# A change to a kernel

A Trainium2 kernel in raw Bass. Each change is traced through the code before it is run; then its result is given, and at the end why.

## The inputs

From the reference program:

~~~python
kernel_name = 'mk_macaron_d1_jaxref_r4_18c11b'
_drawn_inputs = setup_inputs
def setup_inputs(seed: int=0):
    np.random.seed(seed)
    _w = jnp.asarray
    def _L0_attn_setup():
        import jax, jax.numpy as jnp
        import numpy as np
        import math
        E, N, K, R = (256, 16, 4, 64)
        B, L = (2, 512)
        key = jax.random.key(seed)
        ks = jax.random.split(key, 8)
        gn = lambda k, sh, sc: jax.random.normal(k, sh, dtype=jnp.float32) * sc
        W_z = gn(ks[0], (E, E), E ** (-0.5))
        W_params = gn(ks[1], (R + 2 * N, E), E ** (-0.5))
        conv_w = gn(ks[2], (E, 1, K), 0.5)
        dt_std = R ** (-0.5) * 0.1
        W_dt = jax.random.uniform(ks[3], (E, R), jnp.float32, -dt_std, dt_std)
        b_dt = jnp.full((E,), math.log(math.expm1(0.001)), dtype=jnp.float32)
        A_log = jnp.tile(jnp.log(jnp.arange(1, N + 1, dtype=jnp.float32))[None, :], (E, 1))
        D = jnp.ones((E,), dtype=jnp.float32)
        W_out = gn(ks[4], (E, E), E ** (-0.5))
        x = jax.random.normal(ks[5], (B, L, E), dtype=jnp.float32)
        return dict(x=x, W_z=W_z, W_params=W_params, conv_w=conv_w, W_dt=W_dt, b_dt=b_dt, A_log=A_log, D=D, W_out=W_out)
    _L0_attn_in = _L0_attn_setup()
    def _L0_ffn_setup():
        import jax, jax.numpy as jnp
        import numpy as np
        DIM = 256
        HIDDEN = 768
        SCALE = 1.0 / 127.0
        def _dequant(w_int, dtype):
            return w_int.astype(dtype) * jnp.asarray(SCALE, dtype)
        key = jax.random.key(seed)
        k_x, k_g, k_u, k_d = jax.random.split(key, 4)
        x = jax.random.normal(k_x, (4, 512, DIM), dtype=jnp.float32)
        w_gate = jax.random.randint(k_g, (HIDDEN, DIM), -127, 128, dtype=jnp.int32)
        w_up = jax.random.randint(k_u, (HIDDEN, DIM), -127, 128, dtype=jnp.int32)
        w_down = jax.random.randint(k_d, (DIM, HIDDEN), -127, 128, dtype=jnp.int32)
        return {'x': x, 'w_gate': w_gate, 'w_up': w_up, 'w_down': w_down}
    _L0_ffn_in = _L0_ffn_setup()
    _d = {'L0_attn_x': _L0_attn_in['x'], 'L0_attn_W_z': _L0_attn_in['W_z'], 'L0_attn_W_params': _L0_attn_in['W_params'], 'L0_attn_conv_w': _L0_attn_in['conv_w'], 'L0_attn_W_dt': _L0_attn_in['W_dt'], 'L0_attn_b_dt': _L0_attn_in['b_dt'], 'L0_attn_A_log': _L0_attn_in['A_log'], 'L0_attn_D': _L0_attn_in['D'], 'L0_attn_W_out': _L0_attn_in['W_out'], 'L0_ffn_w_gate': _L0_ffn_in['w_gate'], 'L0_ffn_w_up': _L0_ffn_in['w_up'], 'L0_ffn_w_down': _L0_ffn_in['w_down']}
    _x0 = _d['L0_attn_x']
    _d['L0_attn_x'] = jax.random.normal(jax.random.fold_in(jax.random.key(seed), 1), (16, 1024, 256), dtype=_x0.dtype)
    del _x0
    return _d
def setup_inputs(seed=0):
    import zlib
    import numpy as np
    out = dict(_drawn_inputs(seed))
    spreads = {'L0_attn_b_dt': (-6.907255172729492, 0.6), 'L0_attn_D': (1.0, 0.6)}
    factors = {'L0_attn_W_z': 8.0,
     'L0_attn_W_params': 8.0,
     'L0_attn_conv_w': 8.0,
     'L0_attn_W_dt': 8.0,
     'L0_attn_A_log': 8.0,
     'L0_attn_W_out': 8.0}
    for name, (base, spread) in spreads.items():
        noise = np.random.default_rng([zlib.crc32(name.encode()), seed]).standard_normal(out[name].shape)
        drawn = base * np.exp(spread * noise) if base else spread * noise
        out[name] = jnp.asarray(drawn.astype(out[name].dtype))
    for name, factor in factors.items():
        out[name] = (out[name] * factor).astype(out[name].dtype)
    return out
~~~

## The kernel

This version passes the check below. Parts that the changes do not touch are left out, as marked.

~~~python
from contextlib import ExitStack
import numpy as np
import concourse.bass as bass
from concourse import mybir
ALU = mybir.AluOpType
ACT = mybir.ActivationFunctionType
AX_X = mybir.AxisListType.X
F32 = mybir.dt.float32
F32R = mybir.dt.float32r
F16 = mybir.dt.float16
I32 = mybir.dt.int32
P = 128
B, L, E = 16, 1024, 256
HID = 768
N, KW, R = 16, 4, 64
EH = E // P
CH = 512
NC = L // CH
TJ = CH // P
HM = HID // P
AHEAD, DECAYS = 2, 4
HIDS = 3
TANHS = 4
BANKS = 6
EPS = 1e-5
A_MIN = 1e-5
XS = 1024.0
Q = 127.0
GATE_HALF = 0.5 / (XS * Q)
H_SCALE = 0.25 / (XS * Q) ** 2
OUT_SCALE = 1.0 / Q
C_ROW, CD_ROW = 64, 96
PROWS = CD_ROW + N
LOOP_FROM, LOOP_TO = 2, 14
AT = {
    "gate": [2], "op": [3, 3.1, 3.2, 3.3], "ra": [4, 4.1, 4.2, 4.3],
    "dn1": [8, 8.1, 15, 15.1], "rs1": [9, 9.1, 16, 16.1], "dn2": [22, 22.1, 29, 29.1], "rs2": [23, 23.1, 30, 30.1],
    "ln3": [6, 12], "lr3": [6, 12], "lx3": [7, 13], "T3": [9, 15], "Te3": [9, 15], "Tl3": [10, 16],
    "ln2": [10, 16.2], "lr2": [10, 16.2], "lx2": [11, 17], "T2": [12, 18], "Te2": [12, 18],
    "ln1": [21, 27], "lr1": [21, 27], "lx1": [22, 28], "T1": [24, 30], "Te1": [24, 30], "Tl1": [25, 31],
    "pm": [19, 19], "pe": [20, 20], "pl": [21],
    "cv": [20, 21, 20, 21], "thcv": [20, 21, 20, 21], "us": [21, 22, 21, 22], "u0": [23],
    "dt": [22, 22, 25.2, 25.2], "da": [22, 22, 25.2, 25.2], "dl": [23, 23, 26.2, 26.2], "dp": [24, 24, 27.2, 27.2],
    "df": [25, 25, 28.2, 28.2], "dt0": [28.5], "rm": [25, 25, 26, 26], "ai": [26, 26, 27, 27],
    "z": [4, 5, 4, 5], "thz": [4, 5, 4, 5], "zs": [5, 6, 5, 6],
    "gu1": [0, 7], "gu2": [14, 21], "st": [35, 35], "ld": [17, 17], "d": [34, 34],
    "bc": [.9] * 16, "cm": [1.9], "ex": [-.1],
}
PACE = {"gu1": 1, "gu2": 1}
LAGS = {"th": .1, "sh": 1, "hi": 2, "lo": 2.1}
def steps(b):
    ssm, ffn1, ffn2, ln1 = 0 <= b < B, 0 <= b + 1 < B, 0 <= b - 1 < B, 1 <= b + 2 < B
    out = []
    def put(name, i, *ev):
        out.append((AT[name][i], len(out), ev))
    def rows(f, bt):
        for c in range(NC):
            for kind in ("ln", "lr", "lx", "T", "Te") + (("Tl",) if f != 2 else ()):
                put(f"{kind}{f}", c, kind, f, bt, c)
    def hidden(f, bt):
        for c in range(NC):
            for m in range(HM):
                q = AT[f"gu{f}"][c] + m * PACE[f"gu{f}"]
                for lag, ev in ((0, ("gu",)), (LAGS["th"], ("th", "gu")), (LAGS["sh"], ("sh",)), (LAGS["hi"], ("hi",)),
                                (LAGS["lo"], ("lo",))):
                    out.append((q + lag, len(out), ev + (f, bt, c, m)))
    def down(f, bt):
        for c in range(NC):
            for jp in range(2):
                put(f"dn{f}", 2 * c + jp, "dn", f, bt, c, jp)
                put(f"rs{f}", 2 * c + jp, "rs", f, bt, c, jp)
# ... lines 72 to 96 left out
    if ffn1:
# ... lines 98 to 101 left out
            put("pm", c, "pm", b + 1, c)
            put("pe", c, "pe", b + 1, c)
        put("pl", 0, "pl", b + 1)
        for h in range(EH):
            for c in range(NC):
                i = EH * h + c
                put("cv", i, "cv", b + 1, h, c)
                put("thcv", i, "th", "cv", b + 1, h, c)
                put("us", i, "us", b + 1, h, c)
                for kind in ("dt", "da", "dl", "dp", "df", "rm", "ai"):
                    put(kind, i, kind, b + 1, h, c)
            put("d", h, "d", b + 1, h)
        put("u0", 0, "u0", b + 1)
        put("dt0", 0, "dt0", b + 1)
    if ln1:
        for c in range(NC):
            put("ld", c, "ld", b + 2, c)
        rows(1, b + 2)
    first = []
# ... lines 121 to 124 left out
class Counts:
# ... lines 126 to 161 left out
        one, two = self.total[LOOP_FROM - 1], self.total[LOOP_FROM + 1]
# ... lines 163 to 166 left out
    def jobs(ev):
        kind = ev[0]
        if kind == "gu":
            return [ev + ("gate",), ev + ("up",)]
        if kind == "T":
            return [ev + (h,) for h in range(EH)]
        return [ev] if kind in ("dn", "op", "z", "pm", "cv", "dt", "rm") else []
    @staticmethod
    def increments(ev):
        kind = ev[0]
        if kind == "ln":
            return [("stats", 1), ("meanvar", 1)]
        if kind == "Te":
            return [("xhi", EH)] if ev[1] != 2 else []
        if kind == "cm":
            return [("weighted", 1), ("summed", 1)]
        one = {"bc": "c_spread", "gate": "gated", "pe": "c_high", "u0": "u_first", "dt0": "dt_first", "ai": "acc_begun",
               "d": "du", "da": "sp_exp", "dl": "sp_ln", "dp": "sp_sum", "df": "sp_added", "th": "tanh", "hi": "hi",
               "lo": "lo", "lr": "rstd", "lx": "normed", "ex": "decay", "scan": "scanned"}
        if kind in one:
            return [(one[kind], {"gate": EH, "da": 2, "dp": 3, "lr": 4}.get(kind, 1))]
        if kind in ("ld", "st"):
            return [(f"{kind}{ev[2]}", 16)]
        return []
def macaron_kernel(nc, x, W_z, W_params, conv_w, W_dt, b_dt, A_log, D, W_out, w_gate, w_up, w_down, out):
    K = Counts()
    with ExitStack() as ctx:
        def sb(name, shape, dt=F32):
            return ctx.enter_context(nc.sbuf_tensor(name, shape, dt))
        def sem(name):
            return ctx.enter_context(nc.semaphore(name))
# ... lines 198 to 208 left out
        tanh = sb("tanh", [P, TANHS, CH])
# ... lines 210 to 212 left out
        zs = sb("zs", [P, EH, L])
        u = [sb(f"u{i}", [P, EH, 2 + L]) for i in range(2)]
        du = sb("du", [P, EH, L])
        dt = [sb(f"dt{i}", [P, EH, 1 + L]) for i in range(2)]
        params = sb("params", [P, L])
        c_parts = [sb(f"c_parts{i}", [P, L], F32R) for i in range(2)]
        ring = sb("ring", [P, DECAYS + 4, L])
        decay, g, cg = ring[:, 0:DECAYS, :], ring[:, DECAYS:DECAYS + 2, :], ring[:, DECAYS + 2:DECAYS + 4, :]
        acc = [sb(f"acc{i}", [P, EH, L]) for i in range(2)]
        sp_l = sb("sp_l", [P, 2, CH])
        sp_r = sb("sp_r", [P, 2, CH])
        sp_v = sb("sp_v", [P, CH])
        wg_t = sb("wg_t", [P, EH, HID], F16)
        wu_t = sb("wu_t", [P, EH, HID], F16)
        wd_t = sb("wd_t", [P, HM, E], F16)
        wz_t = sb("wz_t", [P, EH, E])
        wp_t = sb("wp_t", [P, EH, PROWS])
        wdt_t = sb("wdt_t", [R + 1, E])
        wo_t = sb("wo_t", [P, EH, E])
        taps = sb("taps", [P, EH, KW])
        tap_diag = sb("tap_diag", [P, EH, KW, P])
# ... lines 234 to 254 left out
        work = [ctx.enter_context(nc.psum_tensor(f"work{i}", [P, CH], F32)) for i in range(BANKS)]
        c_bank = ctx.enter_context(nc.psum_tensor("c_bank", [P, L], F32))
        ready = [sem(f"bank_ready{i}") for i in range(BANKS)]
        free = [sem(f"bank_free{i}") for i in range(BANKS)]
        S = {s: sem(s) for s in K.slope}
        w_landed, w_set, w_turned, w_kept = sem("w_landed"), sem("w_set"), sem("w_turned"), sem("w_kept")
        s_ident, s_exp, s_set, s_flag, s_fix = sem("s_ident"), sem("s_exp"), sem("s_set"), sem("s_flag"), sem("s_fix")
        def wait(eng, what, step, turn, less=0, apart=False):
            if (what, step) not in K.at:
                return
            s, n = K.at[what, step]
            n -= less
            if what in ("ready", "free"):
                s, slope = (ready if what == "ready" else free)[s], K.bank_slope
            else:
                s, slope = S[s], K.slope[s]
            if turn is not None:
                n = eng.to_reg(turn * slope + n) if apart else turn * slope + n
                if apart:
                    eng.wait_ge(s_set, 1)
            eng.wait_ge(s, n)
        def wait_before(eng, what, step, back, turn):
            before = K.prev[what, step]
            if len(before) >= back:
                wait(eng, what, before[-back], turn)
        def bank(job):
            return work[K.bank[job]]
        def done(job):
            return ready[K.bank[job]]
        def freed(job):
            return free[K.bank[job]]
        def parts(eng, part):
            for b in range(-1, LOOP_FROM):
                part(b, None)
            with eng.Fori(0, (LOOP_TO - LOOP_FROM) // 2) as turn:
                for b in (LOOP_FROM, LOOP_FROM + 1):
                    part(b, turn)
            for b in range(LOOP_TO, B + 1):
                part(b, None)
        def row(b, turn):
            return b if turn is None else turn * 2 + b
# ... lines 296 to 299 left out
        def _(sp):
# ... lines 301 to 315 left out
            def part(b, turn):
                for ev in steps(b):
                    if ev[0] == "ld":
                        _, bt, c = ev
                        wait(sp, "free", ("dn", 1, bt - 1, c, 1), turn)
                        src = x[row(bt, turn)].rearrange("(c j p) e -> c p j e", c=NC, p=P)[c]
                        sp.dma_start(x_in[:, c * TJ:(c + 1) * TJ, :], src).then_inc(S[f"ld{c}"], 16)
                    elif ev[0] == "st":
                        _, bt, c = ev
                        wait(sp, "free", ("dn", 2, bt, c, 1), turn)
                        dst = out[row(bt, turn)].rearrange("(c j p) e -> c p j e", c=NC, p=P)[c]
                        sp.dma_start(dst, x_fin[:, c * TJ:(c + 1) * TJ, :]).then_inc(S[f"st{c}"], 16)
# ... lines 328 to 331 left out
        def _(pe):
# ... lines 333 to 335 left out
            def turn_group(blocks):
                nonlocal n
                if n >= BANKS:
                    pe.wait_ge(w_kept, n - BANKS + 1)
                for i, src in enumerate(blocks):
                    k, m = src.shape
                    last = pe.transpose(work[n % BANKS][0:m, i * P:i * P + k], src, ident[0:k, 0:k])
                last.then_inc(w_turned, 1)
                n += 1
# ... lines 345 to 350 left out
            for w in (st_z, st_o):
                turn_group([w[:, h * E + k * P:h * E + (k + 1) * P] for k in range(EH) for h in range(EH)])
            turn_group([st_p[0:R + 2 * N, k * P:(k + 1) * P] for k in range(EH)])
            turn_group([st_dt[:, h * R:(h + 1) * R] for h in range(EH)])
            pe.wait_ge(s_set, 1)
            turn_group([inv_a_u[:, h, :] for h in range(EH)])
            pe.matmul(c_bank[0:1, 0:EH * N], ones[:], tiny[:].rearrange("p h n -> p (h n)"), start=True,
                      stop=True).then_inc(s_flag, 1)
            pe.wait_ge(w_kept, groups)
            pe.wait_ge(s_flag, 3)
            def part(b, turn):
                def take(job):
                    s, n = K.at["free", job]
                    if n > 1:
                        n -= 1
                        pe.wait_ge(free[s], n if turn is None else turn * K.bank_slope + n)
                    return bank(job)
                for ev in steps(b):
                    kind = ev[0]
# ... lines 370 to 377 left out
                    elif kind == "gu":
                        _, f, bt, c, m = ev
                        wait(pe, "free", ("T", 1 if f == 1 else 3, bt, c, EH - 1), turn)
                        for w, name in ((wg_t, "gate"), (wu_t, "up")):
                            job = ev + (name,)
# ... lines 383 to 399 left out
                    elif kind == "op":
                        _, bt, jp = ev
                        wait(pe, "gated", ("gate", bt), turn)
                        dst = take(ev)
                        for j in range(2):
# ... lines 405 to 417 left out
                    elif kind == "pm":
                        _, bt, c = ev
                        wait(pe, "free", ("T", 2, bt, c, EH - 2), turn)
                        wait(pe, "free", ("T", 2, bt, c, EH - 1), turn)
                        dst = take(ev)
                        for k in range(EH):
# ... lines 424 to 447 left out
                    elif kind == "bc":
# ... lines 449 to 452 left out
                        else:
                            wait(pe, "weighted", ("cm", bt - 1, N - 1, EH - 1), turn)
                        for c in range(NC):
                            last = pe.matmul(c_bank[:, c * CH:(c + 1) * CH], pick[C_ROW:P, s:s + 1].to_broadcast([P - C_ROW, P]),
# ... lines 457 to 460 left out
        def _(act):
            act.wait_ge(w_landed, 16 * 11)
            nc.scalar.activation(a_coef[:], a_coef[:], ACT.Exp).then_inc(s_exp, 1)
            act.wait_ge(w_kept, groups)
            act.wait_ge(s_set, 1)
            def part(b, turn):
                for ev in steps(b):
                    kind = ev[0]
                    if kind == "lx":
                        _, f, bt, c = ev
                        slot = K.at["normed", ev][1] % 2
                        src = {1: x_in, 2: x_mid[bt % 2], 3: x_fin}[f]
                        wait(act, "ready", K.was[ev], turn)
                        wait(act, "rstd", ("lr",) + ev[1:], turn)
                        for j in range(TJ):
                            last = nc.scalar.activation(normed[:, j, :], src[:, c * TJ + j, :], ACT.Identity,
                                                        bias=shift[:, slot, j:j + 1], scale=rstd[:, slot, j:j + 1])
                        last.then_inc(S["normed"], 1)
                    elif kind == "Te":
                        _, f, bt, c = ev
                        for h in range(EH):
                            job = ("T", f, bt, c, h)
                            wait(act, "ready", job, turn)
                            if f == 2:
                                if h == 0:
                                    wait(act, "ready", ("z", bt - 1, EH - 1, NC - 1), turn)
                                nc.scalar.activation(xt[:, h, KW - 1 + c * CH:KW - 1 + (c + 1) * CH], bank(job)[:],
                                                     ACT.Copy).then_inc(freed(job), 1)
                            else:
                                if h == 0:
                                    wait(act, "ready", K.was["T", f, bt, c], turn)
                                nc.scalar.activation(xt_hi[c][:, h, :], bank(job)[:], ACT.Copy, scale=XS).then_inc(S["xhi"], 1)
                    elif kind == "th":
                        job = ev[1:] + (("gate",) if ev[1] == "gu" else ())
                        wait(act, "ready", job, turn)
                        before = K.prev["tanh", ev]
                        if len(before) == TANHS:
                            was = before[0][1:]
                            wait(act, "free", was + ("gate",) if was[0] == "gu" else was, turn)
                        slot = K.at["tanh", ev][1] % TANHS
                        nc.scalar.activation(tanh[:, slot, :], bank(job)[:], ACT.Tanh,
                                             scale=GATE_HALF if ev[1] == "gu" else 0.5).then_inc(S["tanh"], 1)
                    elif kind == "hi":
                        _, f, bt, c, m = ev
                        wait(act, "free", ("gu",) + ev[1:] + ("up",), turn)
                        if m == 0:
                            wait(act, "ready", K.was[ev], turn)
                        slot = K.at["hi", ev][1] % HIDS
                        nc.scalar.activation(hid_hi[:, m, :], hid[:, slot, :], ACT.Copy).then_inc(S["hi"], 1)
                    elif kind == "pe":
                        _, bt, c = ev
                        job = ("pm", bt, c)
                        wait(act, "ready", job, turn)
                        wait(act, "ready", ("rm", bt - 1, EH - 1, c), turn)
                        wait(act, "c_spread", ("bc", bt - 2, N - 1), turn)
                        src, t = bank(job), slice(c * CH, (c + 1) * CH)
                        nc.scalar.activation(params[0:R, t], src[0:R, :], ACT.Copy)
                        nc.scalar.activation(params[CD_ROW:CD_ROW + N, t], src[CD_ROW:CD_ROW + N, :], ACT.Copy)
                        nc.scalar.activation(c_parts[bt % 2][C_ROW:C_ROW + N, t], src[C_ROW:C_ROW + N, :], ACT.Copy)
                        nc.scalar.activation(c_parts[bt % 2][CD_ROW:CD_ROW + N, t], src[CD_ROW:CD_ROW + N, :],
                                             ACT.Copy).then_inc(S["c_high"], 1)
                    elif kind == "da":
                        _, bt, h, c = ev
                        job = ("dt",) + ev[1:]
                        wait(act, "ready", job, turn)
                        wait(act, "scanned", ("scan", bt - 2, N - 1, EH - 1), turn)
                        y = dt[bt % 2][:, h, 1 + c * CH:1 + (c + 1) * CH]
                        nc.scalar.activation(y, bank(job)[:], ACT.Abs).then_inc(S["sp_exp"], 1)
                        wait(act, "sp_added", ("df", bt, h - 1, c) if h else ("df", bt - 1, EH - 1, c), turn)
                        nc.scalar.activation(sp_r[:, c, :], bank(job)[:], ACT.Relu).then_inc(freed(job), 1)
                        wait(act, "sp_exp", ev, turn, less=1)
                        nc.scalar.activation(y, y, ACT.Exp, scale=-1.0).then_inc(S["sp_exp"], 1)
                    elif kind == "dl":
                        _, bt, h, c = ev
                        wait(act, "sp_exp", ("da", bt, h, c), turn)
                        wait(act, "sp_sum", ("dp", bt, h - 1, c) if h else ("dp", bt - 1, EH - 1, c), turn)
                        nc.scalar.activation(sp_l[:, c, :], dt[bt % 2][:, h, 1 + c * CH:1 + (c + 1) * CH], ACT.Ln,
                                             bias=1.0).then_inc(S["sp_ln"], 1)
                    elif kind == "ex":
                        _, bt, s, h = ev
                        if s == 0 and h == 0:
                            wait(act, "dt_first", ("dt0", bt), turn)
                        before = K.prev["decay", ev]
                        if len(before) >= DECAYS:
                            wait(act, "scanned", ("scan",) + before[-DECAYS][1:], turn)
                        slot = K.at["decay", ev][1] % DECAYS
                        nc.scalar.activation(decay[:, slot, :], dt[bt % 2][:, h, 0:L], ACT.Exp,
                                             scale=a_coef[:, h, s:s + 1]).then_inc(S["decay"], 1)
            parts(act, part)
        @block.gpsimd
        def _(pool):
            nc.gpsimd.memset(ident[:], 0.0).then_inc(s_ident, 1)
            pool.wait_ge(s_ident, 1)
            nc.gpsimd.affine_select(out=ident[:], in_=ident[:], compare_op=ALU.not_equal, fill=1.0, base=0,
                                    pattern=[[-1, P]], channel_multiplier=1).then_inc(s_ident, 1)
            pool.wait_ge(w_kept, groups)
            pool.wait_ge(s_set, 1)
            def part(b, turn):
                for ev in steps(b):
                    kind = ev[0]
                    if kind == "lr":
                        _, f, bt, c = ev
                        slot = K.at["rstd", ev][1] // 4 % 2
                        r = rstd[:, slot, :]
                        before = K.prev["rstd", ev]
                        if len(before) >= 2:
                            wait(pool, "normed", ("lx",) + before[-2][1:], turn)
                        wait(pool, "meanvar", ("ln",) + ev[1:], turn)
                        nc.gpsimd.tensor_tensor(r, meanvar[:, slot, :, 1], eps[:], ALU.add).then_inc(S["rstd"], 1)
                        wait(pool, "rstd", ev, turn, less=3)
                        nc.gpsimd.tensor_tensor(r, r, minus_half[:], ALU.pow).then_inc(S["rstd"], 1)
                        wait(pool, "rstd", ev, turn, less=2)
                        nc.gpsimd.tensor_tensor(shift[:, slot, :], meanvar[:, slot, :, 0], r, ALU.mult).then_inc(S["rstd"], 1)
                        wait(pool, "rstd", ev, turn, less=1, apart=True)
                        nc.gpsimd.tensor_scalar(shift[:, slot, :], shift[:, slot, :], -1.0, None, ALU.mult).then_inc(S["rstd"], 1)
                    elif kind == "lo":
                        m = ev[4]
                        wait(pool, "hi", ("hi",) + ev[1:], turn)
                        slot = K.at["lo", ev][1] % HIDS
                        nc.gpsimd.tensor_tensor(hid_lo[:, m, :], hid[:, slot, :], hid_hi[:, m, :],
                                                ALU.subtract).then_inc(S["lo"], 1)
                    elif kind == "dp":
                        _, bt, h, c = ev
                        y = dt[bt % 2][:, h, 1 + c * CH:1 + (c + 1) * CH]
                        wait_before(pool, "sp_sum", ev, 1, turn)
                        wait(pool, "sp_ln", ("dl", bt, h, c), turn, apart=True)
                        nc.gpsimd.tensor_scalar(sp_v[:], y, 1.0, 1.0, ALU.add, ALU.subtract).then_inc(S["sp_sum"], 1)
                        wait(pool, "sp_sum", ev, turn, less=2)
                        nc.gpsimd.tensor_tensor(sp_l[:, c, :], sp_l[:, c, :], sp_v[:], ALU.subtract).then_inc(S["sp_sum"], 1)
                        wait(pool, "sp_sum", ev, turn, less=1)
                        nc.gpsimd.tensor_tensor(y, sp_l[:, c, :], y, ALU.add).then_inc(S["sp_sum"], 1)
                    elif kind == "cm":
                        _, bt, s, h = ev
                        if s == 0 and h == 0:
                            wait(pool, "acc_begun", ("ai", bt, EH - 1, NC - 1), turn)
                        wait(pool, "weighted", ev, turn)
                        wait_before(pool, "summed", ev, 2, turn)
                        slot = K.at["weighted", ev][1] % 2
                        nc.gpsimd.tensor_tensor(acc[bt % 2][:, h, :], acc[bt % 2][:, h, :], cg[:, slot, :],
                                                ALU.add).then_inc(S["summed"], 1)
                    elif kind == "d":
                        _, bt, h = ev
                        if h == 0:
                            wait(pool, "u_first", ("u0", bt), turn)
                        wait(pool, "scanned", ("scan", bt - 1, N - 1, h), turn)
                        nc.gpsimd.tensor_tensor(du[:, h, :], u[bt % 2][:, h, 1:1 + L], u[bt % 2][:, h, 0:L],
                                                ALU.subtract).then_inc(S["du"], 1)
            parts(pool, part)
        @block.vector
        def _(dve):
            own = 0
            def then(ins):
                nonlocal own
                own += 1
                ins.then_inc(w_set, 1)
                dve.wait_ge(w_set, own)
# ... lines 617 to 644 left out
            def keep(copies):
                nonlocal n
                dve.wait_ge(w_turned, n + 1)
                for dst, src in copies(work[n % BANKS]):
                    last = nc.vector.tensor_copy(dst, src)
                last.then_inc(w_kept, 1)
                n += 1
            for w in (wg_t, wu_t):
                for k in range(EH):
                    for m0, m1 in ((0, 4), (4, HM)):
                        keep(lambda ps: [(w[:, k, m0 * P:m1 * P], ps[:, 0:(m1 - m0) * P])])
            for m0 in range(0, HM, 2):
                keep(lambda ps: [(wd_t[:, m0:m0 + 2, :].rearrange("p m e -> p (m e)"), ps[:])])
            for w in (wz_t, wo_t):
                keep(lambda ps: [(w[:].rearrange("p k e -> p (k e)"), ps[:])])
            keep(lambda ps: [(wp_t[:, k, a:a + m], ps[:, k * P + o:k * P + o + m]) for k in range(EH)
                             for a, o, m in ((0, 0, R), (C_ROW, R + N, N), (CD_ROW, R + N, N))])
            keep(lambda ps: [(wdt_t[0:R, :], ps[0:R, 0:E])])
            keep(lambda ps: [(inv_a_t[CD_ROW:CD_ROW + N, :], ps[CD_ROW:CD_ROW + N, 0:E])])
            dve.wait_ge(s_flag, 1)
            nc.vector.tensor_reduce(flag_f[:], c_bank[0:1, 0:EH * N], AX_X, ALU.add).then_inc(s_flag, 1)
            dve.wait_ge(s_flag, 2)
            nc.vector.tensor_copy(flag[:], flag_f[:]).then_inc(s_flag, 1)
            dve.wait_ge(s_flag, 3)
            dve.wait_ge(w_kept, groups)
            n_tiny = dve.value_load(flag[0:1, 0:1])
            def program(with_tiny):
                def part(b, turn):
                    for ev in steps(b):
                        kind = ev[0]
                        if kind == "ln":
                            _, f, bt, c = ev
                            slot = K.at["meanvar", ev][1] % 2
# ... lines 678 to 680 left out
                            elif f == 2:
                                wait(dve, "free", ("dn", 1, bt, c, 1), turn)
                            else:
                                wait(dve, "free", ("op", bt, 2 * c + 1), turn)
                            before = K.prev["meanvar", ev]
                            if len(before) >= 2:
# ... lines 687 to 689 left out
                            last.then_inc(S["stats"], 1)
                            wait(dve, "stats", ev, turn, apart=True)
                            for j in range(TJ):
                                last = nc.vector.bn_aggr(meanvar[:, slot, j, :], stats[:, slot, j, :])
                            last.then_inc(S["meanvar"], 1)
                        elif kind == "Tl":
                            _, f, bt, c = ev
                            for h in range(EH):
# ... lines 698 to 700 left out
                                nc.vector.scalar_tensor_tensor(xt_lo[c][:, h, :], bank(job)[:], XS, xt_hi[c][:, h, :],
                                                               ALU.mult, ALU.subtract).then_inc(freed(job), 1)
                        elif kind == "sh":
                            gu = ("gu",) + ev[1:]
                            wait(dve, "tanh", ("th",) + gu, turn)
                            i = K.at["lo", ("lo",) + ev[1:]][1] % HIDS
                            wait_before(dve, "lo", ("lo",) + ev[1:], HIDS, turn)
                            nc.vector.scalar_tensor_tensor(hid[:, i, :], tanh[:, K.at["tanh", ("th",) + gu][1] % TANHS, :], 1.0,
                                                           bank(gu + ("gate",))[:], ALU.add,
                                                           ALU.mult).then_inc(freed(gu + ("gate",)), 1)
                            wait(dve, "free", gu + ("gate",), turn)
                            wait(dve, "ready", gu + ("up",), turn)
                            nc.vector.scalar_tensor_tensor(hid[:, i, :], hid[:, i, :], H_SCALE, bank(gu + ("up",))[:],
                                                           ALU.mult, ALU.mult).then_inc(freed(gu + ("up",)), 1)
                        elif kind == "rs":
                            _, f, bt, c, jp = ev
# ... lines 717 to 720 left out
                            nc.vector.scalar_tensor_tensor(
                                dst[:, t, :].rearrange("p j e -> p (j e)"), bank(job)[:], OUT_SCALE,
                                src[:, t, :].rearrange("p j e -> p (j e)"), ALU.mult, ALU.add).then_inc(freed(job), 1)
                        elif kind == "ra":
                            _, bt, jp = ev
                            job = ("op", bt, jp)
                            t = slice(2 * jp, 2 * jp + 2)
                            wait(dve, f"st{jp // 2}", ("st", bt - 1, jp // 2), turn)
                            wait(dve, "ready", job, turn)
                            nc.vector.tensor_tensor(
                                x_fin[:, t, :].rearrange("p j e -> p (j e)"), bank(job)[:],
                                x_mid[bt % 2][:, t, :].rearrange("p j e -> p (j e)"), ALU.add).then_inc(freed(job), 1)
                        elif kind == "gate":
                            _, bt = ev
                            wait(dve, "summed", ("cm", bt, N - 1, EH - 1), turn)
                            for h in range(EH):
                                nc.vector.scalar_tensor_tensor(acc[bt % 2][:, h, :], acc[bt % 2][:, h, :], 0.25, zs[:, h, :],
                                                               ALU.mult, ALU.mult).then_inc(S["gated"], 1)
                        elif kind == "zs":
                            _, bt, h, c = ev
                            job = ("z",) + ev[1:]
                            wait(dve, "tanh", ("th",) + job, turn)
                            wait(dve, "gated", ("gate", bt - 1), turn)
                            nc.vector.scalar_tensor_tensor(zs[:, h, c * CH:(c + 1) * CH], tanh[:, K.at["tanh", ("th",) + job][1] % TANHS, :], 1.0,
                                                           bank(job)[:], ALU.add, ALU.mult).then_inc(freed(job), 1)
                        elif kind == "pl":
                            _, bt = ev
                            for c in range(NC):
# ... lines 749 to 751 left out
                                nc.vector.tensor_tensor(low, bank(job)[CD_ROW:CD_ROW + N, :], low.bitcast(F32),
                                                        ALU.subtract).then_inc(freed(job), 1)
                        elif kind == "us":
                            _, bt, h, c = ev
                            job = ("cv",) + ev[1:]
                            wait(dve, "tanh", ("th",) + job, turn)
                            wait(dve, "du", ("d", bt - 2, EH - 1), turn)
                            nc.vector.scalar_tensor_tensor(u[bt % 2][:, h, 2 + c * CH:2 + (c + 1) * CH],
                                                           tanh[:, K.at["tanh", ("th",) + job][1] % TANHS, :], 1.0, bank(job)[:],
                                                           ALU.add, ALU.mult).then_inc(freed(job), 1)
                        elif kind == "u0":
                            _, bt = ev
                            wait(dve, "free", ("cv", bt, EH - 1, 0), turn)
                            nc.vector.tensor_copy(u[bt % 2][:, :, 1:2], u[bt % 2][:, :, 2:3]).then_inc(S["u_first"], 1)
                        elif kind == "df":
                            _, bt, h, c = ev
                            y = dt[bt % 2][:, h, 1 + c * CH:1 + (c + 1) * CH]
                            wait(dve, "free", ("dt",) + ev[1:], turn)
                            wait(dve, "sp_sum", ("dp",) + ev[1:], turn)
                            nc.vector.tensor_tensor(y, sp_r[:, c, :], y, ALU.add).then_inc(S["sp_added"], 1)
                        elif kind == "dt0":
                            _, bt = ev
                            for h in range(EH):
                                wait(dve, "sp_added", ("df", bt, h, 0), turn)
                            nc.vector.tensor_copy(dt[bt % 2][:, :, 0:1], dt[bt % 2][:, :, 1:2]).then_inc(S["dt_first"], 1)
                        elif kind == "ai":
                            _, bt, h, c = ev
                            job = ("rm",) + ev[1:]
                            t = acc[bt % 2][:, h, c * CH:(c + 1) * CH]
                            wait(dve, "ready", job, turn)
                            wait(dve, "u_first", ("u0", bt), turn)
                            nc.vector.tensor_tensor(t, bank(job)[:], u[bt % 2][:, h, 1 + c * CH:1 + (c + 1) * CH],
                                                    ALU.mult).then_inc(freed(job), 1)
                            wait(dve, "free", job, turn)
                            nc.vector.scalar_tensor_tensor(t, u[bt % 2][:, h, 2 + c * CH:2 + (c + 1) * CH], d_skip[:, h:h + 1], t,
                                                           ALU.mult, ALU.subtract).then_inc(S["acc_begun"], 1)
                        elif kind == "scan":
                            _, bt, s, h = ev
                            i, a = K.at["scanned", ev][1] % 2, K.at["decay", ("ex",) + ev[1:]][1] % DECAYS
                            if s == 0:
                                wait(dve, "du", ("d", bt, h), turn)
                            wait(dve, "decay", ("ex",) + ev[1:], turn)
                            was = K.prev["scanned", ev][-2:]
                            if len(was) == 2:
                                wait(dve, "weighted", ("cm",) + was[0][1:], turn)
                            scan = nc.vector.tensor_tensor_scan(g[:, i, :], du[:, h, :], decay[:, a, :], 0.0, ALU.add, ALU.mult)
                            if not with_tiny:
# ... lines 799 to 803 left out
                            if len(was) == 2:
                                wait(dve, "summed", ("cm",) + was[0][1:], turn)
                            v = cg[:, i, :]
                            nc.vector.scalar_tensor_tensor(v, dt[bt % 2][:, h, 0:L], tiny[:, h, s:s + 1], u[bt % 2][:, h, 1:1 + L],
                                                           ALU.mult, ALU.mult).then_inc(s_fix, 1)
                            dve.wait_ge(s_fix, at + 2)
                            nc.vector.tensor_tensor_scan(v, decay[:, a, :], v, 0.0, ALU.mult, ALU.add).then_inc(s_fix, 1)
                            dve.wait_ge(s_fix, at + 3)
                            nc.vector.tensor_scalar(g[:, i, :], g[:, i, :], kept[:, h, s:s + 1], None, ALU.mult).then_inc(s_fix, 1)
                            dve.wait_ge(s_fix, at + 4)
                            nc.vector.tensor_tensor(g[:, i, :], g[:, i, :], v, ALU.add).then_inc(S["scanned"], 1)
                        elif kind == "cm":
                            _, bt, s, h = ev
# ... lines 817 to 820 left out
                            if len(was) == 2:
                                wait(dve, "summed", was[0], turn)
                            nc.vector.scalar_tensor_tensor(cg[:, i, :], g[:, i, :], inv_a[:, h, s:s + 1], c_bank[:],
                                                           ALU.mult, ALU.mult).then_inc(S["weighted"], 1)
                parts(dve, part)
            with dve.If(n_tiny > 0):
# ... lines 827 to 829 left out
INS = ("L0_attn_x", "L0_attn_W_z", "L0_attn_W_params", "L0_attn_conv_w", "L0_attn_W_dt", "L0_attn_b_dt", "L0_attn_A_log",
       "L0_attn_D", "L0_attn_W_out", "L0_ffn_w_gate", "L0_ffn_w_up", "L0_ffn_w_down")
def kernel(**inputs):
    import concourse.bacc as bacc
    from concourse.bass_utils import run_bass_kernel_spmd
    nc = bacc.Bacc("TRN2", target_bir_lowering=False, num_devices=1, dynamic_dma_scratch_size=1024)
    arrays, args = {}, []
    for name in INS:
        a = np.ascontiguousarray(inputs[name])
        arrays[name] = a
        args.append(nc.dram_tensor(name, a.shape, mybir.dt.from_np(a.dtype), kind="ExternalInput").ap())
    out = nc.dram_tensor("out", (B, L, E), F32, kind="ExternalOutput").ap()
    macaron_kernel(nc, *args, out)
    return run_bass_kernel_spmd(nc, [arrays], core_ids=[0]).results[0]["out"]
~~~

## The check

Each version is built for the chip and then run in the instruction-level simulator with its race detector on. The run must end, and the outputs must be finite and agree with the reference within bounds. A version can fail by a data race, a semaphore race, a deadlock, NaN or inf, wrong values, a read of memory that it has not written, or a refusal by the build. The simulator fills memory that was never written with NaN and refuses most reads of bytes that still belong to an earlier tile. The race detector takes semaphore waits and drains, with what follows from them, as order. Queue order serves between TensorE's matmuls and transposes, except in the row-tile case below; on another engine it does not order a compute instruction's write after an earlier compute instruction's read, whatever the distance. It also counts as data races, when nothing orders them, two engines on one PSUM bank and 32-partition quadrant, reads included; two matmuls from different row tiles of one tiling mode into one bank and quadrant; and two Pool instructions in which different Q7 cores both read or both write the same 16 partitions, the cores being counted from each operand's start partition. A wait on an engine's compute instruction covers its earlier compute instructions. Most reads of SBUF or PSUM bytes last written under another tensor's name are refused, padding included.

## Change 1, to the kernel above

~~~diff
--- before.py
+++ after.py
@@ -41,7 +41,7 @@
     "pm": [19, 19], "pe": [20, 20], "pl": [21],
     "cv": [20, 21, 20, 21], "thcv": [20, 21, 20, 21], "us": [21, 22, 21, 22], "u0": [23],
     "dt": [22, 22, 25.2, 25.2], "da": [22, 22, 25.2, 25.2], "dl": [23, 23, 26.2, 26.2], "dp": [24, 24, 27.2, 27.2],
-    "df": [25, 25, 28.2, 28.2], "dt0": [28.5], "rm": [25, 25, 26, 26], "ai": [26, 26, 27, 27],
+    "dt0": [28.5], "rm": [25, 25, 26, 26], "ai": [26, 26, 27, 27],
     "z": [4, 5, 4, 5], "thz": [4, 5, 4, 5], "zs": [5, 6, 5, 6],
     "gu1": [0, 7], "gu2": [14, 21], "st": [35, 35], "ld": [17, 17], "d": [34, 34],
     "bc": [.9] * 16, "cm": [1.9], "ex": [-.1],
@@ -108,7 +108,7 @@
                 put("cv", i, "cv", b + 1, h, c)
                 put("thcv", i, "th", "cv", b + 1, h, c)
                 put("us", i, "us", b + 1, h, c)
-                for kind in ("dt", "da", "dl", "dp", "df", "rm", "ai"):
+                for kind in ("dt", "da", "dl", "dp", "rm", "ai"):
                     put(kind, i, kind, b + 1, h, c)
             put("d", h, "d", b + 1, h)
         put("u0", 0, "u0", b + 1)
@@ -181,10 +181,10 @@
         if kind == "cm":
             return [("weighted", 1), ("summed", 1)]
         one = {"bc": "c_spread", "gate": "gated", "pe": "c_high", "u0": "u_first", "dt0": "dt_first", "ai": "acc_begun",
-               "d": "du", "da": "sp_exp", "dl": "sp_ln", "dp": "sp_sum", "df": "sp_added", "th": "tanh", "hi": "hi",
+               "d": "du", "da": "sp_exp", "dl": "sp_ln", "dp": "sp_sum", "th": "tanh", "hi": "hi",
                "lo": "lo", "lr": "rstd", "lx": "normed", "ex": "decay", "scan": "scanned"}
         if kind in one:
-            return [(one[kind], {"gate": EH, "da": 2, "dp": 3, "lr": 4}.get(kind, 1))]
+            return [(one[kind], {"gate": EH, "da": 2, "dp": 3, "dl": 3, "lr": 4}.get(kind, 1))]
         if kind in ("ld", "st"):
             return [(f"{kind}{ev[2]}", 16)]
         return []
@@ -221,7 +221,7 @@
         acc = [sb(f"acc{i}", [P, EH, L]) for i in range(2)]
         sp_l = sb("sp_l", [P, 2, CH])
         sp_r = sb("sp_r", [P, 2, CH])
-        sp_v = sb("sp_v", [P, CH])
+        sp_v = sb("sp_v", [P, 2, CH])
         wg_t = sb("wg_t", [P, EH, HID], F16)
         wu_t = sb("wu_t", [P, EH, HID], F16)
         wd_t = sb("wd_t", [P, HM, E], F16)
@@ -357,7 +357,7 @@
             pe.matmul(c_bank[0:1, 0:EH * N], ones[:], tiny[:].rearrange("p h n -> p (h n)"), start=True,
                       stop=True).then_inc(s_flag, 1)
             pe.wait_ge(w_kept, groups)
-            pe.wait_ge(s_flag, 3)
+            pe.wait_ge(s_flag, 4)
             def part(b, turn):
                 def take(job):
                     s, n = K.at["free", job]
@@ -526,7 +526,7 @@
                         wait(act, "scanned", ("scan", bt - 2, N - 1, EH - 1), turn)
                         y = dt[bt % 2][:, h, 1 + c * CH:1 + (c + 1) * CH]
                         nc.scalar.activation(y, bank(job)[:], ACT.Abs).then_inc(S["sp_exp"], 1)
-                        wait(act, "sp_added", ("df", bt, h - 1, c) if h else ("df", bt - 1, EH - 1, c), turn)
+                        wait(act, "sp_sum", ("dp", bt, h - 1, c) if h else ("dp", bt - 1, EH - 1, c), turn)
                         nc.scalar.activation(sp_r[:, c, :], bank(job)[:], ACT.Relu).then_inc(freed(job), 1)
                         wait(act, "sp_exp", ev, turn, less=1)
                         nc.scalar.activation(y, y, ACT.Exp, scale=-1.0).then_inc(S["sp_exp"], 1)
@@ -534,8 +534,12 @@
                         _, bt, h, c = ev
                         wait(act, "sp_exp", ("da", bt, h, c), turn)
                         wait(act, "sp_sum", ("dp", bt, h - 1, c) if h else ("dp", bt - 1, EH - 1, c), turn)
-                        nc.scalar.activation(sp_l[:, c, :], dt[bt % 2][:, h, 1 + c * CH:1 + (c + 1) * CH], ACT.Ln,
+                        nc.scalar.activation(sp_l[:, c, :], dt[bt % 2][:, h, 1 + c * CH:1 + (c + 1) * CH], ACT.Copy,
                                              bias=1.0).then_inc(S["sp_ln"], 1)
+                        wait(act, "sp_ln", ev, turn, less=2)
+                        nc.scalar.activation(sp_v[:, c, :], sp_l[:, c, :], ACT.Copy, bias=-1.0).then_inc(S["sp_ln"], 1)
+                        wait(act, "sp_ln", ev, turn, less=1)
+                        nc.scalar.activation(sp_l[:, c, :], sp_l[:, c, :], ACT.Ln).then_inc(S["sp_ln"], 1)
                     elif kind == "ex":
                         _, bt, s, h = ev
                         if s == 0 and h == 0:
@@ -582,13 +586,21 @@
                     elif kind == "dp":
                         _, bt, h, c = ev
                         y = dt[bt % 2][:, h, 1 + c * CH:1 + (c + 1) * CH]
-                        wait_before(pool, "sp_sum", ev, 1, turn)
-                        wait(pool, "sp_ln", ("dl", bt, h, c), turn, apart=True)
-                        nc.gpsimd.tensor_scalar(sp_v[:], y, 1.0, 1.0, ALU.add, ALU.subtract).then_inc(S["sp_sum"], 1)
+                        wait(pool, "sp_ln", ("dl", bt, h, c), turn)
+                        nc.gpsimd.tensor_tensor(sp_l[:, c, :], sp_l[:, c, :], sp_v[:, c, :],
+                                                ALU.subtract).then_inc(S["sp_sum"], 1)
                         wait(pool, "sp_sum", ev, turn, less=2)
-                        nc.gpsimd.tensor_tensor(sp_l[:, c, :], sp_l[:, c, :], sp_v[:], ALU.subtract).then_inc(S["sp_sum"], 1)
+                        nc.gpsimd.tensor_tensor(y, sp_l[:, c, :], y, ALU.add).then_inc(S["sp_sum"], 1)
                         wait(pool, "sp_sum", ev, turn, less=1)
-                        nc.gpsimd.tensor_tensor(y, sp_l[:, c, :], y, ALU.add).then_inc(S["sp_sum"], 1)
+                        nc.gpsimd.tensor_tensor(y, sp_r[:, c, :], y, ALU.add).then_inc(S["sp_sum"], 1)
+                    elif kind == "gate":
+                        _, bt = ev
+                        for h in range(EH):
+                            wait(pool, "summed", ("cm", bt, N - 1, h), turn)
+                            if h == 0:
+                                wait(pool, "free", ("z", bt, EH - 1, NC - 1), turn)
+                            nc.gpsimd.tensor_tensor(acc[bt % 2][:, h, :], acc[bt % 2][:, h, :], zs[:, h, :],
+                                                    ALU.mult).then_inc(S["gated"], 1)
                     elif kind == "cm":
                         _, bt, s, h = ev
                         if s == 0 and h == 0:
@@ -657,15 +669,17 @@
                 keep(lambda ps: [(wd_t[:, m0:m0 + 2, :].rearrange("p m e -> p (m e)"), ps[:])])
             for w in (wz_t, wo_t):
                 keep(lambda ps: [(w[:].rearrange("p k e -> p (k e)"), ps[:])])
+            dve.wait_ge(w_kept, n)
+            nc.vector.tensor_scalar(wo_t[:], wo_t[:], 0.25, None, ALU.mult).then_inc(s_flag, 1)
             keep(lambda ps: [(wp_t[:, k, a:a + m], ps[:, k * P + o:k * P + o + m]) for k in range(EH)
                              for a, o, m in ((0, 0, R), (C_ROW, R + N, N), (CD_ROW, R + N, N))])
             keep(lambda ps: [(wdt_t[0:R, :], ps[0:R, 0:E])])
             keep(lambda ps: [(inv_a_t[CD_ROW:CD_ROW + N, :], ps[CD_ROW:CD_ROW + N, 0:E])])
-            dve.wait_ge(s_flag, 1)
+            dve.wait_ge(s_flag, 2)
             nc.vector.tensor_reduce(flag_f[:], c_bank[0:1, 0:EH * N], AX_X, ALU.add).then_inc(s_flag, 1)
-            dve.wait_ge(s_flag, 2)
+            dve.wait_ge(s_flag, 3)
             nc.vector.tensor_copy(flag[:], flag_f[:]).then_inc(s_flag, 1)
-            dve.wait_ge(s_flag, 3)
+            dve.wait_ge(s_flag, 4)
             dve.wait_ge(w_kept, groups)
             n_tiny = dve.value_load(flag[0:1, 0:1])
             def program(with_tiny):
@@ -730,12 +744,6 @@
                             nc.vector.tensor_tensor(
                                 x_fin[:, t, :].rearrange("p j e -> p (j e)"), bank(job)[:],
                                 x_mid[bt % 2][:, t, :].rearrange("p j e -> p (j e)"), ALU.add).then_inc(freed(job), 1)
-                        elif kind == "gate":
-                            _, bt = ev
-                            wait(dve, "summed", ("cm", bt, N - 1, EH - 1), turn)
-                            for h in range(EH):
-                                nc.vector.scalar_tensor_tensor(acc[bt % 2][:, h, :], acc[bt % 2][:, h, :], 0.25, zs[:, h, :],
-                                                               ALU.mult, ALU.mult).then_inc(S["gated"], 1)
                         elif kind == "zs":
                             _, bt, h, c = ev
                             job = ("z",) + ev[1:]
@@ -763,16 +771,9 @@
                             _, bt = ev
                             wait(dve, "free", ("cv", bt, EH - 1, 0), turn)
                             nc.vector.tensor_copy(u[bt % 2][:, :, 1:2], u[bt % 2][:, :, 2:3]).then_inc(S["u_first"], 1)
-                        elif kind == "df":
-                            _, bt, h, c = ev
-                            y = dt[bt % 2][:, h, 1 + c * CH:1 + (c + 1) * CH]
-                            wait(dve, "free", ("dt",) + ev[1:], turn)
-                            wait(dve, "sp_sum", ("dp",) + ev[1:], turn)
-                            nc.vector.tensor_tensor(y, sp_r[:, c, :], y, ALU.add).then_inc(S["sp_added"], 1)
                         elif kind == "dt0":
                             _, bt = ev
-                            for h in range(EH):
-                                wait(dve, "sp_added", ("df", bt, h, 0), turn)
+                            wait(dve, "sp_sum", ("dp", bt, EH - 1, NC - 1), turn)
                             nc.vector.tensor_copy(dt[bt % 2][:, :, 0:1], dt[bt % 2][:, :, 1:2]).then_inc(S["dt_first"], 1)
                         elif kind == "ai":
                             _, bt, h, c = ev
~~~

### Trace

1. Hunks in order.
- `AT`, the `steps` loop and `increments`: event `df` and semaphore `sp_added` go; `dl` gives 3 increments on `sp_ln`.
- `sp_v` becomes `[P, 2, CH]`, 2 KiB more per partition.
- PE start: `s_flag` wait 3 becomes 4.
- ACT `da`: the Relu waits on `sp_sum` of the previous `dp`.
- ACT `dl`: three activations over `sp_l`, `sp_v`, `sp_l`.
- Pool `dp`: three tensor_tensor operations, the last adding `sp_r`; `wait_before` is gone.
- Pool `gate`: new, over `acc` and `zs`.
- DVE start: `wo_t` scaled by 0.25; `s_flag` thresholds shift by one.
- DVE: `gate` and `df` removed; `dt0` waits on `sp_sum`.

2. Arithmetic of `dl` and `dp`. With y = e, `ACT.Copy, bias=1.0` gives w = fl(1+e), `bias=-1.0` gives w−1 in `sp_v`, and Ln gives ln w. Pool forms ln w − (w−1), then + y, then + `sp_r`. The old code took `sp_v` from `y, 1.0, 1.0, ALU.add, ALU.subtract`, the same two roundings, and `df` added `sp_r` last. The values agree up to the Ln unit's own affine. The Trainium skill gives ACTIVATE as func(scale·in + bias) with fp32 arithmetic and immediate scale and bias, so a biased Copy is a legal operand form. Ln sees w between 1 and 2: no NaN.

3. Are the three ACT operations ordered among themselves? Suppose `sp_ln` stands at 0. For the first `dl`, K.at is 3. The second operation waits `less=2`, value 1, so `sp_l` is written before it is read. The third waits `less=1`, value 2, so the read of `sp_l` into `sp_v` is over before Ln overwrites it. The second event ends at 6 and waits 4 and 5; the slope is formed from the same increments list, so a loop trip adds its total. Pool waits 3 or 6, the full event.

4. Slot reuse in `sp_l`, `sp_v` and `sp_r`. For h=1, c=0, `dl` waits `("dp", bt, 0, 0)` at full count before its first write. That count covers Pool's reads of `sp_l`, `sp_v` and `sp_r` for c=0. For h=0 it waits on `("dp", bt-1, EH-1, c)`; for the first batch the key is absent and nothing has used the buffers. The Relu into `sp_r` waits on the same `dp` event, whose third increment is exactly the instruction that reads `sp_r`. In the positions, `da` at 25.2 follows `dp` at 24, and `dl` at 26.2 follows it too; no wait points forward.

5. Pool `dp` without `wait_before`. That wait stood before the next event's write of the single `sp_v`; the old `less=1` wait already covered the read of `sp_v`. Pool no longer writes `sp_v`. For the first event `sp_sum` goes 1, 2, 3, with waits at 1 and 2; the second waits 4 and 5. Can the earlier event's third increment stand in for this event's first? The value 4 needs four increments, all from Pool in one queue, and a wait on a compute instruction covers its engine's earlier compute instructions. The first operation reads `sp_l` and `sp_v` after `sp_ln`, and `y` is read by ACT only in `dl`'s first operation, also covered. `sp_r` was written by the Relu on ACT before `dl`. The operands all start at partition 0, so the same Q7 cores own the same partitions throughout. The dropped `apart=True` belonged to a tensor_scalar; other tensor_tensor operations on Pool take plain waits, such as the first one in `lr`.

6. Readers of `dt`. `dt0` now waits `("dp", bt, EH-1, NC-1)`, at 27.2 against 28.5; it is the last of the batch's four `dp` events, so Pool's whole `y` is complete. `ex` waits `dt_first`, given by DVE after that wait, and DVE's own tiny-path read of `dt` follows it in DVE's program. The next overwrite, Abs of bt+2, waits `scanned` of bt, which follows `dt0` and so every `dp` of bt. Closed.

7. Pool `gate`. Does Pool wait on something it has yet to issue? DVE's old gate waited on the same last `cm`, while DVE itself has to feed `weighted` for that `cm`; hence `cm(bt, 15, 1)` stands before `gate(bt)` in the event list, and Pool walks the same list. For h=0 it waits `summed` of `cm(bt,15,0)`, for h=1 of `cm(bt,15,1)`. Each covers the last write to its half of `acc`. The other wait is `free` of `("z", bt, 1, 1)`. The `zs` positions [5,6,5,6] give the order (0,0), (1,0), (0,1), (1,1), so that job is the last and its DVE increment covers all four writes of `zs`. Pool touches no PSUM, only a semaphore. Registers of the loop turn serve as in other Pool waits.

8. After `gate`. PE `op` waits `gated` at full count, EH = 2, unchanged. `zs(bt+1)` waits `gated(bt)` before overwriting, which now covers Pool's read. `acc[bt % 2]` is next written by `ai(bt+2)`: that waits `ready` of an `rm` issued on PE behind `op(bt)`, itself behind `gated`. No bare WAR remains there.

9. What did DVE's removed waits carry? Its gate waited for `summed` of the last `cm`. Later DVE writes to `cg` have their own `wait(dve, "summed", was[0], turn)`. `us` writing `u[bt % 2]` follows `ai(bt-2)` and Pool `d(bt-2)`: the latter is waited as `du`; the former reaches DVE through `acc_begun`, Pool's `cm` and those `summed` waits. Tiny-path reads are waited by `s_fix`. `df`'s wait on `free` of `dt` guarded `sp_r`, which DVE no longer touches.

10. Start-up. `dve.wait_ge(w_kept, n)` covers the copies into `wo_t` before its in-place scaling. `s_flag` then gets one increment from the matmul and one from the scaling; value 2 needs both, in either order, since the reduce issues only after it. Then 3, then 4. PE waits 4, so both the `wo_t` writes and `c_bank` reads are over. PE's matmul does not depend on `s_flag`, so no cycle forms. The factor 0.25 is a power of two, so moving it from `acc` to `wo_t` keeps the result.

11. Names and space. No printed line still names `sp_added` or `df`. Parts of `Counts`, `steps` and PE are left out; the verdict cannot rest on them. The SBUF total cannot be formed because lines 198 to 208, 210 to 212 and 234 to 254 are left out; the printed tensors alone are near 147 KiB after the 2 KiB growth, so room is a residual doubt, not a finding.

12. Weighing. No step leads to a certain fault. The riskiest new access is Pool's read of `zs` in `gate`, closed by `wait(pool, "free", ("z", bt, EH - 1, NC - 1), turn)`, with the reverse direction closed by the `gated` wait in `zs`. Space in SBUF is the main remaining risk. The forecast is a pass.

Verdict before the run: it passes the check (chance of passing: 81 in 100).

### Result

The version passed the check.

## Why change 1 passed

A near version failed with a data race:

~~~text
RaceCondition: Single-core race (core 0)
WRITE(dt0) without proper synchronization with prior op READ(dt0) which is Activation instruction #99, but this WRITE is only synchronized with Activation instructions through #91.
Prior Instruction I-4784 : ACT Activation out=[dt.float32@ring_set+2048:[[8192, 128], [1, 1024]]] in=[dt.float32@dt0_set+1025:[[2050, 128], [1, 1024]], 0, dt.float32@a_coef_set+16:[[32, 128], [1, 1]], 0] func=ActivationFunctionType.Exp  update:S[decay]++1
[cut]
~~~

From that version to this one:

~~~diff
--- before.py
+++ after.py
@@ -774,6 +774,5 @@
                         elif kind == "dt0":
                             _, bt = ev
-                            for h in range(EH):
-                                wait(dve, "sp_sum", ("dp", bt, h, 0), turn)
+                            wait(dve, "sp_sum", ("dp", bt, EH - 1, NC - 1), turn)
                             nc.vector.tensor_copy(dt[bt % 2][:, :, 0:1], dt[bt % 2][:, :, 1:2]).then_inc(S["dt_first"], 1)
                         elif kind == "ai":
~~~

The weak place is `dt0`, whose increment on `dt_first` releases the `ex` activations that read `dt[bt % 2][:, h, 0:L]`, both halves c of both h. In the kernel before the change the last write of `y` was `df` on DVE. `df` stands at 28.2 and `dt0` at 28.5 in the same DVE program, so a wait on `dt_first` covered `df` for (1, 1) as well.

The change moves that last write to Pool's `dp`, so DVE must wait for it. The four `dp` events of the first batch end `sp_sum` at 3, 6, 9 and 12. The passing line waits for `("dp", bt, EH - 1, NC - 1)`, value 12.

The near version waited for `("dp", bt, h, 0)`, values 3 and 9, leaving `dp` for (1, 1) open. Its message names an Exp read of `dt0_set+1025`, the h = 1 row, with `a_coef_set+16`, which is s = 0. The conflicting write is not named; it is likely Pool's write of `y` for (1, 1), ordered only after earlier ACT work (#91, likely in `dl`) while the read is #99. The deciding rule is the check's: a wait on an engine's compute instruction covers that engine's earlier compute instructions.

On a chip. No chip run of this version is shown, and a pass in the simulator leaves that open.

The trace in hindsight. The forecast was right, and step 6 decided it: "it is the last of the batch's four `dp` events" matches the line that the near version lacked.

Step 5 is false where it says "`y` is read by ACT only in `dl`'s first operation": `da` reads `y` in its Exp, and `ex` reads the same `dt` columns later. The `ex` read is the one in the near version's message; step 6 covers it.

The order in steps 7 and 8 (`cm` before `gate`, `op` after it, the index of `z`) rested on left-out lines; the pass supports it under the checker. The pass also settles step 11's doubt about space.

To carry over. When the last write of a buffer moves from the engine that raises the release signal to another engine, list every piece that the released reader covers, and check that the signalling engine waits for the last of the moved writes.
